# A change to a kernel

A Trainium2 kernel in raw Bass. Each change is traced through the code before it is run; then its result is given, and at the end why.

## The inputs

From the reference program:

~~~python
kernel_name = 'mk_xattn_ffn_d1_seqx_r4_6466b8'
~~~

The reference program's inputs, by name, type and shape:

~~~text
x: float32 [16, 128, 512]
ctx_2048: float32 [16, 128, 512]
L0_xattn_Wq: float32 [512, 512]
L0_xattn_Wk: float32 [128, 512]
L0_xattn_Wv: float32 [128, 512]
L0_xattn_Wfc: float32 [512, 512]
L0_xattn_bfc: float32 [512]
L0_ffn_w_gating: float32 [2, 512, 2048]
L0_ffn_w_linear: float32 [2048, 512]
~~~

## The kernel

This version passes the check below. Parts that the changes do not touch are left out, as marked.

~~~python
from contextlib import ExitStack
import concourse.bass as bass
from concourse import mybir
F32 = mybir.dt.float32
F32R = mybir.dt.float32r
F16 = mybir.dt.float16
BF16 = mybir.dt.bfloat16
FP8 = mybir.dt.float8e4
ALU = mybir.AluOpType
ACT = mybir.ActivationFunctionType
AX_X = mybir.AxisListType.X
AX_XY = mybir.AxisListType.XY
P = 128
D = 512
KT = D // P
BATCHES = 16
SEQ = 128
NB = 4
TOK = NB * SEQ
BLOCKS = BATCHES // NB
HEADS, GROUPS, HD = 32, 8, 16
HPG = HEADS // GROUPS
PAIRS = GROUPS // 2
HIDDEN = 2048
HT = HIDDEN // P
# ... lines 26 to 28 left out
TILES = NB * GROUPS
LAG = 3
PBUF = LAG + 1
VPARTS = 3
VW = VPARTS * HD + 1
UHEADS = 2 * HPG
USES = HEADS // UHEADS
CHUNK = 1024
MAX_ROWS = 4
SROWS = 96
W_KV, W_Q, W_FC, W_GATE, W_LIN = 0, 1, 3, 5, 5 + HT
CHUNKS = W_LIN + HT // 2
# ... lines 41 to 44 left out
W_SLOTS = 15
W_LAG = 4
W_BEFORE_MOVES = [(W_PLACES, 9), (9, 12), (12, W_SLOTS)]
W_AT_QUERY = [(5, 7), (7, 8), (8, 9), (9, 12)]
# ... lines 49 to 66 stand in the diff
        def sb(name, shape, dt):
            return ctx.enter_context(nc.sbuf_tensor(name, shape, dt))
        def shared(first, second):
            with ExitStack() as inner:
                a = [inner.enter_context(nc.sbuf_tensor(*s)) for s in first]
# ... lines 72 to 75 left out
        wk = sb("wk", [P, 2, KT, P], F32R)
        wv = sb("wv", [P, KT, 2, P], F32R)
        wq = sb("wq", [P, 2, KT, D], F32R)
        wfc = sb("wfc", [P, 2, KT, D], F32R)
        wgate8 = sb("wgate8", [P, HT, KT, 2, P], FP8)
        wlin8 = sb("wlin8", [P, HT, D], FP8)
        bias = sb("bias", [P, D], F32)
        ident = sb("ident", [P, P], F32)
# ... lines 84 to 86 left out
        stage2 = sb("stage2", [P, CHUNK], F32)
        xin = sb("xin", [P, NB, D], F32)
        x1 = sb("x1", [P, NB, D], F32)
        xn2 = sb("xn2", [P, D], F32)
        cin, khl = shared([("cin", [P, KT, TOK], F32)], [("khl", [P, 2, 2, TOK], F32R)])
        cq = sb("cq", [P, 2, KT, TOK], F32R)
        xT, p32, phi, plo = shared(
            [("xT", [P, 2, KT, TOK], F32R)],
            [("p32", [P, PBUF, TOK], F32), ("phi", [P, PBUF, TOK], F16), ("plo", [P, PBUF, TOK], F16)])
        parity = sb("parity", [P, 2], F32)
        spare = sb("spare", [P, 1], F32)
        xn, qs = shared([("xn", [P, NB, D], F32)], [("qs", [P, PAIRS, HPG, TOK], F32R)])
        ks = sb("ks", [P, PAIRS, 2, TOK], F32R)
        vt = sb("vt", [P, NB, GROUPS, VW], BF16)
# ... lines 101 to 107 stand in the diff
        orec = sb("orec", [P, 2, UHEADS], F32)
        ao = sb("ao", [P, D], F32)
        stage3, aoT = shared([("stage3", [P, CHUNK], F32)], [("aoT", [P, 2, KT, P], F32R)])
        x2T = sb("x2T", [P, KT, TOK], FP8)
        y = sb("y", [P, D], BF16)
        bn1 = sb("bn1", [P, NB, 6], F32)
        mv1 = sb("mv1", [P, NB, 2], F32)
        var1 = sb("var1", [P, NB], F32)
        rstd1 = sb("rstd1", [P, NB], F32)
        bn2 = sb("bn2", [P, 6], F32)
        mv2 = sb("mv2", [P, 2], F32)
        var2 = sb("var2", [P, 1], F32)
# ... lines 120 to 127 stand in the diff
        w_in = [sem(f"w_in{i}") for i in range(W_PLACES)]
        b_in = sem("b_in")
        k_stacked = sem("k_stacked")
        q_stacked = [sem(f"q_stacked{p}") for p in range(PAIRS)]
# ... lines 132 to 142 left out
        xT_done, xT_hi, xT_lo = sem("xT_done"), sem("xT_hi"), sem("xT_lo")
        k_done, k_hi, k_lo = sem("k_done"), sem("k_hi"), sem("k_lo")
# ... lines 145 to 148 left out
        s_done, max_ok, mhi_ok, mneg_ok, mT_done, mrow_ok = (
            sem("s_done"), sem("max_ok"), sem("mhi_ok"), sem("mneg_ok"), sem("mT_done"), sem("mrow_ok"))
        st_done, p32_ok, phi_ok, plo_ok = sem("st_done"), sem("p32_ok"), sem("phi_ok"), sem("plo_ok")
        pv_done, osum_ok, orec_ok, ao_ok = sem("pv_done"), sem("osum_ok"), sem("orec_ok"), sem("ao_ok")
        aoT_done, aoT_hi, aoT_lo, fc_done = sem("aoT_done"), sem("aoT_hi"), sem("aoT_lo"), sem("fc_done")
        x1_ok, stat2, mv2_ok, var2_ok, rstd2_ok, xn2_ok, x2T_done, x2T_ok = (
            sem("x1_ok"), sem("stat2"), sem("mv2_ok"), sem("var2_ok"), sem("rstd2_ok"), sem("xn2_ok"),
            sem("x2T_done"), sem("x2T_ok"))
# ... lines 157 to 159 left out
        lin_done, y_ok, out_ok = sem("lin_done"), sem("y_ok"), sem("out_ok")
        def tok(b):
            return slice(b * SEQ, (b + 1) * SEQ)
        def place_of(c):
            return c % W_PLACES if c < W_SLOTS else W_PLACES_LATE[c % len(W_PLACES_LATE)]
        def slot_chunk(n):
            c = W_SLOTS + n // 2
# ... lines 167 to 172 left out
                return x1[:, 2 * p - 4:2 * p - 2, :].rearrange("p b n -> p (b n)")
            return stage2[:, :] if p == 4 else stage3[:, :]
        def chunk_in(c):
# ... lines 176 to 183 stand in the diff
            def load_chunk(c):
                before = [e for e in range(c) if place_of(e) == place_of(c)]
                if before:
                    sp.wait_ge(w_used, before[-1] + 1)
                sp.dma_start(chunk_place(c), w_d[c]).then_inc(chunk_in(c)[0], 16)
            def stack_k(t):
                sp.wait_ge(k_lo, 2 * (t + 1))
                for pair in range(PAIRS):
                    for slot, part in enumerate((0, 0, 1)):
                        sp.dma_start(ks[32 * slot:32 * slot + 32, pair, :, :].bitcast(F32),
                                     khl[32 * pair:32 * pair + 32, part, :, :].bitcast(F32)).then_inc(k_stacked, 16)
            def stack_q(t):
                sp.wait_ge(q_lo, HPG * (t + 1))
                for pair in range(PAIRS):
                    for slot, part in enumerate((0, 1, 0)):
                        sp.dma_start(qs[32 * slot:32 * slot + 32, pair, :, :].bitcast(F32),
                                     cq[32 * pair:32 * pair + 32, part, :, :].bitcast(F32)).then_inc(q_stacked[pair], 16)
            def stack_max(t, i):
                sp.wait_ge(mrow_ok, NB * t + i + 1)
                n = PAIRS * HPG
                for r in range(MAX_ROWS):
                    sp.dma_start(qs[SROWS + r:SROWS + r + 1, :, :, tok(i)].rearrange("o a j k -> o (a j) k").bitcast(F32),
                                 mrow[r * n:(r + 1) * n, i % 2, :].bitcast(F32)).then_inc(m_stacked[i % 2], 16)
# ... lines 207 to 212 left out
            def residual_input(t, i):
                if not is_first(t):
                    sp.wait_ge(stored[i], 16 * t)
                elif i == 0:
                    sp.wait_ge(w_used, W_SLOTS)
                sp.dma_start(x1[:, i, :], x_d[t, i]).then_inc(x1_in[i], 16)
            def moves(t, last):
                first = is_first(t)
                for stage_n, stack in enumerate((stack_k, stack_q, lambda t: stack_max(t, 0))):
                    if first:
# ... lines 223 to 225 left out
                if not last:
                    sp.wait_ge(k_stacked, 16 * K_MOVES * (t + 1))
                    sp.dma_start(cin[:, :, :], ctx_d[t + 1]).then_inc(c_in, 16)
                    for b in range(NB):
                        next_input(t, b)
                for n in range(SLOTS):
# ... lines 232 to 239 stand in the diff
                        residual_input(t, i - 1)
                residual_input(t, NB - 1)
            for b in range(NB):
# ... lines 243 to 257 left out
        def _(pe):
            def three(out, a, b, first, last):
                pe.matmul(out, a[1], b[0], start=first, stop=False)
                pe.matmul(out, a[0], b[1], start=False, stop=False)
                return pe.matmul(out, a[0], b[0], start=False, stop=last)
            def project_k(t):
# ... lines 264 to 273 stand in the diff
                if not is_first(t):
                    pe.wait_ge(orec_ok, NB * USES * t)
                for b in range(NB):
                    out = O[b // 2][:, 2 * P * (b % 2):2 * P * (b % 2) + 2 * P]
                    for k in range(KT):
                        for part in (1, 0):
                            mm = pe.matmul(out, cq[:, part, k, tok(b)], wv[:, k, :, :].rearrange("p a n -> p (a n)"),
                                           start=k == 0 and part == 1, stop=k == KT - 1 and part == 0)
                    if b % 2:
# ... lines 283 to 302 stand in the diff
                    pe.wait_ge(q_lo, HPG * t + j - 1)
                for k in range(KT):
                    mm = three(A[j % 2][:, :], [wq[:, p, k, j * P:(j + 1) * P] for p in range(2)],
                               [xT[:, p, k, :] for p in range(2)], k == 0, k == KT - 1)
# ... lines 307 to 327 stand in the diff
                if g == 0:
                    pe.wait_ge(m_stacked[i % 2], 16 * MAX_ROWS * (NB // 2 * t + i // 2 + 1))
                    if is_first(t) and i == 0:
                        pe.wait_ge(sel_in, 1)
                if n >= 2:
                    pe.wait_ge(phi_ok, TILES * t + n - 1)
                pe.matmul(T[n % 2][:, :], ks[0:SROWS + MAX_ROWS, g // 2, g % 2, tok(i)],
                          qs[0:SROWS + MAX_ROWS, g // 2, :, tok(i)], start=True, stop=True).then_inc(st_done, 1)
            def weigh_values(t, n):
                i, g = divmod(n, GROUPS)
                m = n // 2
                pe.wait_ge(plo_ok, TILES * t + n + 1)
                if n == 0:
                    pe.wait_ge(v_ok, t + 1)
                if n % 2 == 0 and m >= 2:
                    pe.wait_ge(orec_ok, NB * USES * t + m - 1)
                for j in range(HPG):
# ... lines 345 to 347 left out
                    mm = pe.matmul(out, phi[:, n % PBUF, tok(j)], vt[:, i, g, :], start=False, stop=True)
                mm.then_inc(pv_done, 1)
            def turn_out(t, i, out=G[1]):
                pe.wait_ge(ao_ok, USES * (NB * t + i + 1))
                if i:
                    pe.wait_ge(x1_ok, NB * t + i)
                elif not is_first(t):
                    pe.wait_ge(ff_ok, HT * t)
                for k in range(KT):
                    mm = pe.transpose(out[:, k * P:(k + 1) * P], ao[:, k * P:(k + 1) * P], ident[:, :])
                mm.then_inc(aoT_done, 1)
            def project_out(t, i, lo=0, hi=KT, out=G[1]):
                if lo == 0:
                    pe.wait_ge(aoT_lo, NB * t + i + 1)
                    if is_first(t) and i == 0:
                        pe.wait_ge(w_used, W_FC + 2)
                for k in range(lo, hi):
                    mm = three(out[:, :], [aoT[:, p, k, :] for p in range(2)], [wfc[:, p, k, :] for p in range(2)],
# ... lines 366 to 376 stand in the diff
                for k in range(KT):
                    mm = pe.transpose((out or x2_bank[i])[:, k * P:(k + 1) * P], xn2[:, k * P:(k + 1) * P], ident[:, :])
                mm.then_inc(x2T_done, 1)
            turn = pe.alloc_register("turn")
            def in_register(value):
                if isinstance(value, int):
                    return value
                pe.reg_mov(turn, value)
                return turn
            def up_gate(f, u, step=None, lo=0, hi=NB):
                step = u if step is None else step
                cols = slice(lo * SEQ, hi * SEQ)
                count = in_register(HT * f + step if step else NB * f + hi)
                pe.wait_ge(w_used, W_LIN)
                pe.wait_ge(gate_ok if step else x2T_ok, count)
                if step and lo:
                    pe.wait_ge(x2T_ok, NB * f + hi)
                for k in range(KT):
                    mm = pe.matmul(G[0][:, cols], wgate8[:, u, k, 0, :], x2T[:, k, cols], start=k == 0, stop=k == KT - 1)
                mm.then_inc(gate_done, 1)
            def up_ff(f, u, step=None, lo=0, hi=NB):
                step = u if step is None else step
                cols = slice(lo * SEQ, hi * SEQ)
                if step:
                    count = in_register(HT * f + step)
                    pe.wait_ge(w_used, W_LIN)
                    pe.wait_ge(ff_ok, count)
                for k in range(KT):
                    mm = pe.matmul(G[1][:, cols], wgate8[:, u, k, 1, :], x2T[:, k, cols], start=k == 0, stop=k == KT - 1)
                mm.then_inc(ff_done, 1)
            def down(f, i, lo, hi, steps=HT, out=G[0]):
                if lo == hi:
                    return
                if lo == 0:
                    count = in_register(NB * f + i if i else HT * f + steps)
                    pe.wait_ge(w_used, CHUNKS)
                    pe.wait_ge(y_ok if i else act_ok, count)
                for h in range(lo, hi):
                    mm = pe.matmul(out[:, :], act8[:, h, tok(i)], wlin8[:, h, :], start=h == 0, stop=h == HT - 1)
                if hi == HT:
# ... lines 417 to 449 stand in the diff
                    if n < TILES:
# ... lines 451 to 474 stand in the diff
            step(BLOCKS - 1, True)
            f = BLOCKS - 1
            for step_n, (u, lo, hi) in enumerate(LAST_STEPS):
                up_gate(f, u, step_n, lo, hi)
                up_ff(f, u, step_n, lo, hi)
                if step_n == 0:
                    pe.wait_ge(mrow_ok, NB * BLOCKS)
                    turn_out(f, NB - 1, A[0])
                if step_n == 2:
                    project_out(f, NB - 1, out=A[0])
                if step_n == 5:
                    turn_x2(f, NB - 1, A[1])
            for i in range(NB):
                down(f, i, 0, HT, len(LAST_STEPS), G[i % 2])
        @block.scalar
        def _(act):
# ... lines 491 to 495 left out
            def context_hi(t, k):
                if k == 0:
                    act.wait_ge(c_in, 16 * (t + 1))
                    if not is_first(t):
                        for pair in range(PAIRS):
                            act.wait_ge(q_stacked[pair], 16 * Q_MOVES * t)
                act.copy(cq[:, 0, k, :], cin[:, k, :]).then_inc(c_hi, 1)
            def values_half(t):
                for h in range(2):
                    act.wait_ge(v_done, 2 * t + h + 1)
                    act.copy(vhalf[:, 2 * h:2 * h + 2, :],
                             O[h][:, :].rearrange("p (b a n) -> p b a n", b=2, a=2)[:, :, 1, :]).then_inc(v_half, 1)
            def values_hi(t):
                act.wait_ge(v_sum, 2 * t + 2)
                act.copy(vt[:, :, :, 0:HD], vsum[:, :, :].rearrange("p b (g d) -> p b g d", g=GROUPS)).then_inc(v_hi, 1)
            def values_mid(t):
                act.wait_ge(v_rest, t + 1)
                act.copy(vt[:, :, :, HD:2 * HD],
                         vrest[:, :, :].rearrange("p b (g d) -> p b g d", g=GROUPS)).then_inc(v_mid, 1)
            def xT_high(t, b):
# ... lines 516 to 522 stand in the diff
                    act.wait_ge(parity_ok, 1)
# ... lines 524 to 530 stand in the diff
            def max_rows(t, i):
                act.wait_ge(mT_done, NB * t + i + 1)
                act.copy(mrow[:, i % 2, :], A[0][0:64, 0:P]).then_inc(mrow_ok, 1)
            def weights(t, n):
                act.wait_ge(st_done, TILES * t + n + 1)
                if n >= PBUF:
                    act.wait_ge(plo_ok, TILES * t + n - PBUF + 1)
                act.activation(p32[:, n % PBUF, :], T[n % 2][:, :], ACT.Exp, scale=QUARTER).then_inc(p32_ok, 1)
                if n >= PBUF:
                    act.wait_ge(pv_done, TILES * t + n - PBUF + 1)
                act.activation(phi[:, n % PBUF, :], T[n % 2][:, :], ACT.Exp, scale=QUARTER).then_inc(phi_ok, 1)
            def out_hi(t, i, src=G[1]):
                if is_first(t) and i == 0:
# ... lines 544 to 552 stand in the diff
                cols = slice(lo * SEQ, hi * SEQ)
                b = step % 2
                act.wait_ge(gate_done, HT * f + step + 1)
                if step >= 2:
                    act.wait_ge(prod_ok, HT * f + step - 1)
                if step == 0:
                    act.wait_ge(v_ok, f + 2 if not (isinstance(f, int) and f == BLOCKS - 1) else BLOCKS)
                act.copy(gate[:, b, cols], G[0][:, cols]).then_inc(gate_ok, 1)
                act.wait_ge(ff_done, HT * f + step + 1)
                act.copy(ff[:, b, cols], G[1][:, cols]).then_inc(ff_ok, 1)
                act.wait_ge(gate_ok, HT * f + step + 1)
                act.activation(gate[:, b, cols], gate[:, b, cols], ACT.Gelu_apprx_tanh).then_inc(gelu_ok, 1)
            def down_out(f, i, src=G[0]):
# ... lines 566 to 568 left out
                act.copy(y[:, :], src[:, :]).then_inc(y_ok, 1)
# ... lines 570 to 577 left out
            def step(t, last):
                first = is_first(t)
                if first:
                    for k in range(KT):
                        context_hi(t, k)
                    for b in range(NB):
                        xT_high(t, b)
                    square_hi(W_Q, wq, 0)
                    square_hi(W_Q + 1, wq, 1)
                    keys_hi(t)
                    square_hi(W_FC, wfc, 0)
# ... lines 589 to 632 stand in the diff
            step(0, False)
            with act.Fori(1, BLOCKS - 1) as t:
# ... lines 635 to 637 left out
            for step_n, (u, lo, hi) in enumerate(LAST_STEPS):
                up_out(f, step_n, lo, hi)
                if step_n == 0:
                    out_hi(f, NB - 1, A[0])
                if step_n == 5:
                    x2_out(f, NB - 1, A[1])
            for i in range(NB):
                down_out(f, i, G[i % 2])
        @block.vector
        def _(dve):
            def low(dst, src, high):
                return dve.tensor_tensor(dst, src, high.bitcast(F32), ALU.subtract)
# ... lines 650 to 666 left out
            def chunk(c):
                if c < W_GATE:
                    square_lo(c, wfc, c - W_FC)
                else:
                    weight_fp8(c)
            def context_lo(t, k):
                dve.wait_ge(c_hi, KT * t + k + 1)
                low(cq[:, 1, k, :], cin[:, k, :], cq[:, 0, k, :]).then_inc(c_lo, 1)
            turn = dve.alloc_register("turn")
            def norm_stats(t, b):
                count = NB * t + b + 1
                dve.wait_ge(x_in[b], 16 * (t + 1))
                dve.bn_stats(bn1[:, b, :], xin[:, b, :]).then_inc(stat1, 1)
                if not isinstance(count, int):
                    dve.reg_mov(turn, count)
                    count = turn
                dve.wait_ge(consts, 1)
                dve.wait_ge(stat1, count)
                dve.bn_aggr(mv1[:, b, :], bn1[:, b, :]).then_inc(mv1_ok, 1)
                dve.wait_ge(mv1_ok, count)
                dve.tensor_scalar(var1[:, b:b + 1], mv1[:, b, 1:2], EPS, None, ALU.add).then_inc(var1_ok, 1)
            def norm_apply(t, b):
                dve.wait_ge(rstd1_ok, NB * t + b + 1)
                if b == 0 and not is_first(t):
                    dve.wait_ge(st_done, TILES * t)
                dve.tensor_scalar(xn[:, b, :], xin[:, b, :], mv1[:, b, 0:1], rstd1[:, b:b + 1],
                                  ALU.subtract, ALU.mult).then_inc(xn_ok, 1)
            def keys_lo(t):
                if is_first(t):
# ... lines 696 to 702 stand in the diff
                    dve.wait_ge(v_half, 2 * t + h + 1)
                    dve.tensor_tensor(vsum[:, 2 * h:2 * h + 2, :],
                                      O[h][:, :].rearrange("p (b a n) -> p b a n", b=2, a=2)[:, :, 0, :],
# ... lines 706 to 725 stand in the diff
                                         ALU.mult, ALU.subtract).then_inc(mneg_ok, 1)
            def sums(t, m):
                b = m % 2
                o = O[b][:, 0:UHEADS * VW].rearrange("p (h c) -> p h c", h=UHEADS)
                dve.wait_ge(pv_done, TILES * t + 2 * m + 2)
# ... lines 731 to 734 left out
            def divide(t, m):
                i, u = divmod(m, USES)
                b = m % 2
                if u == 0 and not (is_first(t) and i == 0):
                    dve.wait_ge(aoT_done, NB * t + i)
                dve.wait_ge(orec_ok, NB * USES * t + m + 1)
                dve.tensor_tensor(ao[:, u * P:(u + 1) * P].rearrange("p (h d) -> p h d", h=UHEADS),
                                  osum[:, b, :].rearrange("p (h d) -> p h d", h=UHEADS),
                                  orec[:, b, :].rearrange("p (h o) -> p h o", o=1).broadcast_to([P, UHEADS, HD]),
                                  ALU.mult).then_inc(ao_ok, 1)
            def out_lo(t, i, src=G[1]):
                dve.wait_ge(aoT_hi, NB * t + i + 1)
                low(aoT[:, 1, :, :], src[:, :].rearrange("p (k n) -> p k n", k=KT), aoT[:, 0, :, :]).then_inc(aoT_lo, 1)
            def residual(t, i, src=G[1]):
                dve.wait_ge(fc_done, NB * t + i + 1)
                dve.wait_ge(xb_ok, NB * t + i + 1)
                dve.tensor_tensor(x1[:, i, :], x1[:, i, :], src[:, :], ALU.add).then_inc(x1_ok, 1)
                dve.wait_ge(x1_ok, NB * t + i + 1)
                dve.bn_stats(bn2[:, :], x1[:, i, :]).then_inc(stat2, 1)
                dve.wait_ge(consts, 1)
                dve.wait_ge(stat2, NB * t + i + 1)
                dve.bn_aggr(mv2[:, :], bn2[:, :]).then_inc(mv2_ok, 1)
                dve.wait_ge(mv2_ok, NB * t + i + 1)
                dve.tensor_scalar(var2[:, :], mv2[:, 1:2], EPS, None, ALU.add).then_inc(var2_ok, 1)
            def norm2_apply(t, i):
                dve.wait_ge(rstd2_ok, NB * t + i + 1)
                dve.tensor_scalar(xn2[:, :], x1[:, i, :], mv2[:, 0:1], rstd2[:, 0:1],
                                  ALU.subtract, ALU.mult).then_inc(xn2_ok, 1)
            def product(f, step, lo=0, hi=NB):
                cols = slice(lo * SEQ, hi * SEQ)
                dve.wait_ge(gelu_ok, HT * f + step + 1)
                if step >= 2:
                    dve.wait_ge(act_ok, HT * f + step - 1)
                dve.tensor_tensor(prod[:, step % 2, cols], gate[:, step % 2, cols], ff[:, step % 2, cols],
                                  ALU.mult).then_inc(prod_ok, 1)
            def act_fp8(f, u, step=None, lo=0, hi=NB):
                step = u if step is None else step
                cols = slice(lo * SEQ, hi * SEQ)
                dve.wait_ge(w_used, CHUNKS)
                dve.wait_ge(prod_ok, HT * f + step + 1)
                dve.tensor_scalar(act8[:, u, cols], prod[:, step % 2, cols], FP8_MAX, -FP8_MAX, ALU.min, ALU.max,
                                  saturate=False).then_inc(act_ok, 1)
            def finish(f, i):
                dve.wait_ge(y_ok, NB * f + i + 1)
# ... lines 779 to 784 stand in the diff
                                      AX_XY, ALU.add).then_inc(parity_ok, 1)
                    for b in range(NB):
# ... lines 787 to 793 left out
                    for b in range(NB):
                        xT_low(t, b)
                    square_lo(W_Q, wq, 0)
                    square_lo(W_Q + 1, wq, 1)
                    keys_lo(t)
                    values_sum(t)
# ... lines 800 to 857 stand in the diff
                            norm_stats(t + 1, STATS_IN_SLOT[n])
                        if n in CONTEXT_IN_SLOT:
                            context_lo(t + 1, CONTEXT_IN_SLOT[n])
                        if n >= TILES:
# ... lines 862 to 869 stand in the diff
                weight_lo(W_KV, [(wk[:, 1, :, :], kv[0], wk[:, 0, :, :]), (wv[:, :, 1, :], kv[1], wv[:, :, 0, :])])
            step(0, False)
# ... lines 872 to 875 left out
            for step_n, (u, lo, hi) in enumerate(LAST_STEPS):
                product(f, step_n, lo, hi)
                act_fp8(f, u, step_n, lo, hi)
                if step_n == 0:
                    out_lo(f, NB - 1, A[0])
                if step_n == 2:
                    residual(f, NB - 1, A[0])
# ... lines 883 to 887 left out
        def _(pool):
# ... lines 889 to 906 left out
            def weights_lo(t, n):
                pool.wait_ge(phi_ok, TILES * t + n + 1)
# ... lines 909 to 915 left out
            def step(t, last):
                first = is_first(t)
                if first:
# ... lines 919 to 921 left out
                if not first:
                    norm2_rstd(t - 1, NB - 1)
                values_low(t)
                for n in range(SLOTS):
                    i, g = divmod(n, GROUPS)
                    if n < TILES:
# ... lines 928 to 934 stand in the diff
                add_bias(t, NB - 1)
            pool.memset(ident[:, :], 0.0).then_inc(filled, 1)
# ... lines 937 to 941 left out
            pool.affine_select(out=ident[:, :], in_=ident[:, :], compare_op=ALU.not_equal, fill=1.0, base=0,
                               pattern=[[-1, P]], channel_multiplier=1).then_inc(filled, 1)
            pool.wait_ge(filled, 3)
            rows = max_sel[SROWS:P, :, :]
# ... lines 946 to 956 left out
def kernel(**inputs):
# ... lines 958 to 964 left out
    wk = host("L0_xattn_Wk").T.reshape(KT, P, P).transpose(1, 0, 2)
# ... lines 966 to 985 left out
~~~

## The check

Each version is built for the chip and then run in the instruction-level simulator with its race detector on. The run must end, and the outputs must be finite and agree with the reference within bounds. A version can fail by a data race, a semaphore race, a deadlock, NaN or inf, wrong values, a read of memory that it has not written, or a refusal by the build. The simulator fills memory that was never written with NaN and refuses most reads of bytes that still belong to an earlier tile. The race detector takes semaphore waits and drains, with what follows from them, as order. Queue order serves between TensorE's matmuls and transposes, except in the row-tile case below; on another engine it does not order a compute instruction's write after an earlier compute instruction's read, whatever the distance. It also counts as data races, when nothing orders them, two engines on one PSUM bank and 32-partition quadrant, reads included; two matmuls from different row tiles of one tiling mode into one bank and quadrant; and two Pool instructions in which different Q7 cores both read or both write the same 16 partitions, the cores being counted from each operand's start partition. A wait on an engine's compute instruction covers its earlier compute instructions. Most reads of SBUF or PSUM bytes last written under another tensor's name are refused, padding included.

## Change 1, to the kernel above

~~~diff
--- before.py
+++ after.py
@@ -49,18 +49,43 @@
 SLOTS = TILES + LAG + 1
 K_MOVES = PAIRS * 3
 Q_MOVES = 3
-SCORES_BESIDE = {4: [(0, 0), (0, 1)], 5: [(0, 2), (0, 3)], 6: [(0, 4), (0, 5)], 7: [(0, 6), (0, 7)],
-                 10: [(1, 0)], 11: [(1, 1)], 12: [(1, 2)], 13: [(1, 3)], 14: [(1, 4)], 15: [(1, 5)]}
-SCORES_IN_SLOT = {0: (1, 6), 1: (1, 7)}
-SCORES_IN_SLOT.update({2 + s: (2, s) for s in range(GROUPS)})
-SCORES_IN_SLOT.update({11 + s: (3, s) for s in range(GROUPS)})
-MAX_BESIDE = 9
-MAX_IN_SLOT = {2: 1, 11: 2, 20: 3}
+SCORE_ORDER = {
+    True: [(b, 2 * pair + h) for pair in range(PAIRS) for b in range(2) for h in range(2)]
+    + [(b, s) for b in range(2, NB) for s in range(GROUPS)],
+    False: [(b, s) for b in range(NB) for s in range(GROUPS)],
+}
+BESIDE = {
+    True: {u: 2 for u in range(4, 16)},
+    False: {4: 2, 5: 2, 6: 2, 7: 2, 8: 0, 9: 0, 10: 1, 11: 1, 12: 2, 13: 2, 14: 2, 15: 2},
+}
+IN_SLOT = {
+    True: {n: 1 for n in (8, 9, 10, 11, 12, 13, 14, 15)},
+    False: {n: 1 for n in (0, 2, 3, 4, 6, 7, 9, 10, 11, 12, 13, 14, 15, 16)},
+}
+MAX_BESIDE = {True: 12, False: 9}
+MAX_IN_SLOT = {True: {2: 1, 11: 2, 20: 3}, False: {2: 1, 11: 2, 20: 3}}
+def score_table(first):
+    order, n, beside, in_slot, before = SCORE_ORDER[first], 0, {}, {}, {}
+    for u in range(HT):
+        if u == MAX_BESIDE[first]:
+            before[0] = n
+        k = BESIDE[first].get(u, 0)
+        beside[u] = order[n:n + k]
+        n += k
+    for slot in range(TILES):
+        if slot in MAX_IN_SLOT[first]:
+            before[MAX_IN_SLOT[first][slot]] = n
+        k = IN_SLOT[first].get(slot, 0)
+        in_slot[slot] = order[n:n + k]
+        n += k
+    assert n == TILES
+    return beside, in_slot, before
+SCORES = {first: score_table(first) for first in (True, False)}
 LAST_STEPS = ([(u, 0, NB - 1) for u in range(HT // 2)] + [(u, NB - 1, NB) for u in range(HT // 2)]
               + [(u, 0, NB) for u in range(HT // 2, HT)])
 CONTEXT_IN_SLOT = {20: 0, 22: 1, 28: 2, 30: 3}
 STATS_IN_SLOT = {23: 0, 25: 1, 27: 2, 31: 3}
-K_SLOT = TILES + 1
+K_SLOT = TILES
 def xattn_ffn_kernel(nc, x_d, ctx_d, w_d, bfc_d, out_d):
     ctx = ExitStack()
     with ctx:
@@ -101,7 +126,7 @@
         vhalf, vsum, vrest, gate, ff, prod = shared(
             [("vhalf", [P, NB, P], F32), ("vsum", [P, NB, P], F32), ("vrest", [P, NB, P], F32)],
             [("gate", [P, 2, TOK], BF16), ("ff", [P, 2, TOK], BF16), ("prod", [P, 2, TOK], BF16)])
-        mx = sb("mx", [P, 2, PAIRS, HPG], F32)
+        mx = sb("mx", [P, 2, 2, PAIRS, HPG], F32)
         mneg = sb("mneg", [P, P], F32R)
         mrow = sb("mrow", [64, 2, P], F32R)
         osum = sb("osum", [P, 2, P], F32)
@@ -120,8 +145,9 @@
         rstd2 = sb("rstd2", [P, 1], F32)
         bank = [ctx.enter_context(nc.psum_tensor(f"bank{i}", [P, D], F32)) for i in range(8)]
         A, T, O, G = bank[0:2], bank[2:4], bank[4:6], bank[6:8]
-        x_banks = [A[0], A[1], G[0], G[1]]
-        x2_bank = [A[1], A[1], T[1], G[1]]
+        x_bank = [T[0], G[0], A[1], T[1]]
+        k_bank = A[0]
+        x2_bank = [A[1], A[1], T[0], G[1]]
         x_in = [sem(f"x_in{b}") for b in range(NB)]
         x1_in = [sem(f"x1_in{b}") for b in range(NB)]
         c_in = sem("c_in")
@@ -176,8 +202,8 @@
             return w_in[place_of(c)], 16 * sum(place_of(e) == place_of(c) for e in range(c + 1))
         def is_first(t):
             return isinstance(t, int) and t == 0
-        def x_bank(t, b):
-            return x_banks[b] if is_first(t) else A[b % 2]
+        def position(t, i, s):
+            return SCORE_ORDER[is_first(t)].index((i, s))
         block = ctx.enter_context(nc.Block())
         @block.sync
         def _(sp):
@@ -232,8 +258,8 @@
                     i, g = divmod(n, GROUPS)
                     if first and slot_chunk(n):
                         load_chunk(slot_chunk(n))
-                    if n - 1 in MAX_IN_SLOT:
-                        stack_max(t, MAX_IN_SLOT[n - 1])
+                    if n - 1 in MAX_IN_SLOT[first]:
+                        stack_max(t, MAX_IN_SLOT[first][n - 1])
                     if g == 0 and i and not first:
                         store(t - 1, i - 1)
                     if g == 2 and 1 <= i < NB:
@@ -264,10 +290,10 @@
                 if is_first(t):
                     pe.wait_ge(w_used, W_KV + 1)
                 else:
-                    pe.wait_ge(phi_ok, TILES * t)
+                    pe.wait_ge(mrow_ok, NB * t)
                 for k in range(KT):
                     pe.wait_ge(c_lo, KT * t + k + 1)
-                    mm = three(T[0][:, :], [wk[:, p, k, :] for p in range(2)], [cq[:, p, k, :] for p in range(2)],
+                    mm = three(k_bank[:, :], [wk[:, p, k, :] for p in range(2)], [cq[:, p, k, :] for p in range(2)],
                                k == 0, k == KT - 1)
                 mm.then_inc(k_done, 1)
             def project_v(t):
@@ -283,20 +309,22 @@
                         mm.then_inc(v_done, 1)
             def turn_x(t, b):
                 pe.wait_ge(xn_ok, NB * t + b + 1)
-                if b == 0 and not is_first(t):
-                    pe.wait_ge(mrow_ok, NB * t)
-                if b == 1 and not is_first(t):
-                    pe.wait_ge(x2T_ok, NB * t - 2)
-                if b >= 2 and not is_first(t):
-                    pe.wait_ge(xT_lo, NB * t + b - 1)
+                if not is_first(t):
+                    if b == 0 or b == 3:
+                        pe.wait_ge(phi_ok, TILES * t)
+                    elif b == 1:
+                        pe.wait_ge(y_ok, NB * (t - 1))
+                    elif b == 2:
+                        pe.wait_ge(x2T_ok, NB * t - 2)
                 if is_first(t) and b == 0:
                     pe.wait_ge(consts, 1)
                 for k in range(KT):
-                    mm = pe.transpose(x_bank(t, b)[:, k * P:(k + 1) * P], xn[:, b, k * P:(k + 1) * P], ident[:, :])
+                    mm = pe.transpose(x_bank[b][:, k * P:(k + 1) * P], xn[:, b, k * P:(k + 1) * P], ident[:, :])
                 mm.then_inc(xT_done, 1)
             def project_q(t, j):
                 if j == 0:
                     pe.wait_ge(xT_lo, NB * t + NB)
+                    pe.wait_ge(k_lo, 2 * (t + 1))
                     if is_first(t):
                         pe.wait_ge(w_used, W_Q + 2)
                 if j >= 2:
@@ -307,21 +335,23 @@
                 mm.then_inc(q_done, 1)
             def scores(t, i, s):
                 pair, j0 = s // 2, 2 * (s % 2)
-                n = GROUPS * i + s
+                n = position(t, i, s)
                 if n == 0:
                     pe.wait_ge(k_stacked, 16 * K_MOVES * (t + 1))
                 if i == 0 and s % 2 == 0:
                     pe.wait_ge(q_stacked[pair], 16 * Q_MOVES * (t + 1))
                 if n >= 2:
                     pe.wait_ge(max_ok, TILES * t + n - 1)
-                if i and s == 1:
-                    pe.wait_ge(mrow_ok, NB * t + i)
+                for turned, before in SCORES[is_first(t)][2].items():
+                    if before <= n < before + 2 and n % 2:
+                        pe.wait_ge(mrow_ok, NB * t + turned + 1)
                 for j in range(2):
-                    mm = pe.matmul(A[(s + 1) % 2][:, 2 * SEQ * j:2 * SEQ * (j + 1)], qs[0:SROWS, pair, j0 + j, tok(i)],
+                    mm = pe.matmul(A[(n + 1) % 2][:, 2 * SEQ * j:2 * SEQ * (j + 1)], qs[0:SROWS, pair, j0 + j, tok(i)],
                                    ks[0:SROWS, pair, :, tok(i)], start=True, stop=True)
                 mm.then_inc(s_done, 1)
             def turn_max(t, i):
                 pe.wait_ge(mneg_ok, NB * t + i + 1)
+                pe.wait_ge(max_ok, TILES * t + SCORES[is_first(t)][2][i])
                 pe.transpose(A[0][:, 0:P], mneg[:, :].bitcast(F32), ident[:, :]).then_inc(mT_done, 1)
             def scores_t(t, n):
                 i, g = divmod(n, GROUPS)
@@ -366,11 +396,13 @@
                                k == 0, k == KT - 1)
                 if hi == KT:
                     mm.then_inc(fc_done, 1)
-            def turn_x2(t, i, out=None):
+            def turn_x2(t, i, out=None, last=False):
                 if i == 0:
                     pe.wait_ge(max_ok, TILES * (t + 1) - 1)
                 elif i == 1:
                     pe.wait_ge(x2T_ok, NB * t + 1)
+                elif i == 2 and not last:
+                    pe.wait_ge(xT_lo, NB * (t + 1) + 1)
                 elif i == 2:
                     pe.wait_ge(phi_ok, TILES * (t + 1))
                 pe.wait_ge(xn2_ok, NB * t + i + 1)
@@ -417,33 +449,34 @@
                     mm.then_inc(lin_done, 1)
             def step(t, last):
                 first = is_first(t)
+                beside, in_slot, _ = SCORES[first]
                 if first:
                     for b in range(NB):
                         turn_x(t, b)
                     project_k(t)
                     project_v(t)
                 else:
-                    turn_x(t, 1)
+                    turn_x(t, 2)
+                    turn_x(t, 3)
+                    project_v(t)
                     turn_out(t - 1, NB - 1)
-                    turn_x(t, 2)
-                    project_v(t)
-                    turn_x(t, 3)
-                    project_out(t - 1, NB - 1)
+                    turn_x2(t - 1, NB - 2)
                 for j in range(HPG):
                     project_q(t, j)
-                    if j == 1 and not first:
+                    if j == 0 and not first:
+                        project_out(t - 1, NB - 1)
+                    if j == 2 and not first:
                         turn_x2(t - 1, NB - 1)
                 for u in range(HT):
-                    beside = SCORES_BESIDE.get(u, [])
                     if not first:
                         up_gate(t - 1, u)
-                    if u == MAX_BESIDE:
+                    if u == MAX_BESIDE[first]:
                         turn_max(t, 0)
-                    for i, s in beside[:1]:
+                    for i, s in beside[u][:1]:
                         scores(t, i, s)
                     if not first:
                         up_ff(t - 1, u)
-                    for i, s in beside[1:]:
+                    for i, s in beside[u][1:]:
                         scores(t, i, s)
                 for n in range(SLOTS):
                     i, g = divmod(n, GROUPS)
@@ -451,24 +484,27 @@
                         scores_t(t, n)
                     if not first and n < TILES:
                         down(t - 1, i, *(LIN_PIECES if i else LIN_PIECES_FIRST)[g])
-                    if n in MAX_IN_SLOT:
-                        turn_max(t, MAX_IN_SLOT[n])
-                    if n in SCORES_IN_SLOT:
-                        scores(t, *SCORES_IN_SLOT[n])
+                    if n in MAX_IN_SLOT[first]:
+                        turn_max(t, MAX_IN_SLOT[first][n])
+                    for b, s in in_slot.get(n, []):
+                        scores(t, b, s)
                     if 0 <= n - LAG < TILES:
                         weigh_values(t, n - LAG)
-                    if g == 4 and 1 <= i < NB:
+                    if g == 5 and 1 <= i < NB:
                         turn_out(t, i - 1)
-                    if g == 6 and 1 <= i < NB:
-                        project_out(t, i - 1, 0, KT // 2)
-                    if g == 7 and 1 <= i < NB:
-                        project_out(t, i - 1, KT // 2, KT)
-                    if g == 3 and i >= 2:
+                    if g < 2 and i >= 2:
+                        project_out(t, i - 2, g * KT // 2, (g + 1) * KT // 2)
+                    if g == 5 and 2 <= i < NB:
                         turn_x2(t, i - 2)
-                    if n == K_SLOT and not last:
-                        project_k(t + 1)
-                if not last:
-                    turn_x(t + 1, 0)
+                    if not last:
+                        if n == K_SLOT:
+                            project_k(t + 1)
+                        if n == TILES + 1:
+                            turn_x(t + 1, 0)
+                        if n == TILES + 3:
+                            turn_x(t + 1, 1)
+                if last:
+                    turn_x2(t, NB - 2, last=True)
             step(0, False)
             with pe.Fori(1, BLOCKS - 1) as t:
                 step(t, False)
@@ -516,7 +552,7 @@
                 act.wait_ge(xT_done, NB * t + b + 1)
                 if b == 0 and not is_first(t):
                     act.wait_ge(pv_done, TILES * t)
-                act.copy(xT[:, 0, :, tok(b)], x_bank(t, b)[:, :].rearrange("p (k n) -> p k n", k=KT)).then_inc(xT_hi, 1)
+                act.copy(xT[:, 0, :, tok(b)], x_bank[b][:, :].rearrange("p (k n) -> p k n", k=KT)).then_inc(xT_hi, 1)
             def keys_hi(t):
                 act.wait_ge(k_done, t + 1)
                 if is_first(t):
@@ -524,7 +560,7 @@
                 if not is_first(t):
                     act.wait_ge(k_stacked, 16 * K_MOVES * t)
                 for a in range(2):
-                    act.activation(khl[:, 0, a, :], T[0][:, :], ACT.Identity, scale=parity[:, a:a + 1]).then_inc(k_hi, 1)
+                    act.activation(khl[:, 0, a, :], k_bank[:, :], ACT.Identity, scale=parity[:, a:a + 1]).then_inc(k_hi, 1)
             def queries_hi(t, j):
                 act.wait_ge(q_done, HPG * t + j + 1)
                 act.copy(cq[:, 0, j, :], A[j % 2][:, :]).then_inc(q_hi, 1)
@@ -544,9 +580,14 @@
                     act.wait_ge(w_used, W_SLOTS)
                 act.wait_ge(aoT_done, NB * t + i + 1)
                 act.copy(aoT[:, 0, :, :], src[:, :].rearrange("p (k n) -> p k n", k=KT)).then_inc(aoT_hi, 1)
+            turn = act.alloc_register("turn")
             def x2_out(t, i, src=None):
+                count = NB * t + i + 1
+                if not isinstance(count, int):
+                    act.reg_mov(turn, count)
+                    count = turn
                 act.wait_ge(consts, 1)
-                act.wait_ge(x2T_done, NB * t + i + 1)
+                act.wait_ge(x2T_done, count)
                 act.activation(x2T[:, :, tok(i)], (src or x2_bank[i])[:, :].rearrange("p (k n) -> p k n", k=KT), ACT.Copy,
                                saturate=False).then_inc(x2T_ok, 1)
             def up_out(f, step, lo=0, hi=NB):
@@ -589,44 +630,49 @@
                     square_hi(W_FC + 1, wfc, 1)
                     values_half(t)
                 else:
-                    xT_high(t, 1)
+                    xT_high(t, 2)
+                    xT_high(t, 3)
+                    values_half(t)
                     out_hi(t - 1, NB - 1)
-                    xT_high(t, 2)
-                    values_half(t)
-                    xT_high(t, 3)
+                    x2_out(t - 1, NB - 2)
                 values_hi(t)
                 values_mid(t)
                 if not first:
                     act.activation(spare[:, :], parity[:, 0:1], ACT.Gelu_apprx_tanh)
                 for j in range(HPG):
                     queries_hi(t, j)
-                    if j == 1 and not first:
+                    if j == 2 and not first:
                         x2_out(t - 1, NB - 1)
                 if first:
                     select_rows()
                 for u in range(HT):
                     if not first:
                         up_out(t - 1, u)
-                    if u == MAX_BESIDE:
+                    if u == MAX_BESIDE[first]:
                         max_rows(t, 0)
                 for n in range(SLOTS):
                     i, g = divmod(n, GROUPS)
-                    if n in MAX_IN_SLOT:
-                        max_rows(t, MAX_IN_SLOT[n])
-                    if g == 5 and 1 <= i < NB:
+                    if n in MAX_IN_SLOT[first]:
+                        max_rows(t, MAX_IN_SLOT[first][n])
+                    if g == 6 and 1 <= i < NB:
                         out_hi(t, i - 1)
                     if n < TILES:
                         weights(t, n)
-                    if g == 6 and not first:
+                    if g == 6 and not first and i < NB:
                         down_out(t - 1, i)
-                    if g == 3 and i >= 2:
+                    if g == 5 and 2 <= i < NB:
                         x2_out(t, i - 2)
                     if n in CONTEXT_IN_SLOT and not last:
                         context_hi(t + 1, CONTEXT_IN_SLOT[n])
-                    if n == K_SLOT and not last:
-                        keys_hi(t + 1)
-                if not last:
-                    xT_high(t + 1, 0)
+                    if not last:
+                        if n == K_SLOT:
+                            keys_hi(t + 1)
+                        if n == TILES + 1:
+                            xT_high(t + 1, 0)
+                        if n == TILES + 3:
+                            xT_high(t + 1, 1)
+                if last:
+                    x2_out(t, NB - 2)
             half = KT * P
             weight_hi(W_KV, [(wk[:, 0, :, :], chunk_place(W_KV)[:, 0:half].rearrange("p (k n) -> p k n", k=KT)),
                              (wv[:, :, 0, :], chunk_place(W_KV)[:, half:2 * half].rearrange("p (k n) -> p k n", k=KT))])
@@ -696,7 +742,7 @@
                     dve.wait_ge(parity_ok, 1)
                 dve.wait_ge(k_hi, 2 * (t + 1))
                 for a in range(2):
-                    dve.scalar_tensor_tensor(khl[:, 1, a, :], T[0][:, :], parity[:, a:a + 1], khl[:, 0, a, :].bitcast(F32),
+                    dve.scalar_tensor_tensor(khl[:, 1, a, :], k_bank[:, :], parity[:, a:a + 1], khl[:, 0, a, :].bitcast(F32),
                                              ALU.mult, ALU.subtract).then_inc(k_lo, 1)
             def values_sum(t):
                 for h in range(2):
@@ -706,20 +752,23 @@
                                       vhalf[:, 2 * h:2 * h + 2, :], ALU.add).then_inc(v_sum, 1)
             def xT_low(t, b):
                 dve.wait_ge(xT_hi, NB * t + b + 1)
-                low(xT[:, 1, :, tok(b)], x_bank(t, b)[:, :].rearrange("p (k n) -> p k n", k=KT),
+                low(xT[:, 1, :, tok(b)], x_bank[b][:, :].rearrange("p (k n) -> p k n", k=KT),
                     xT[:, 0, :, tok(b)]).then_inc(xT_lo, 1)
             def queries_lo(t, j):
                 dve.wait_ge(q_hi, HPG * t + j + 1)
                 low(cq[:, 1, j, :], A[j % 2][:, :], cq[:, 0, j, :]).then_inc(q_lo, 1)
             def maxima(t, i, s):
                 pair, j0 = s // 2, 2 * (s % 2)
-                dve.wait_ge(s_done, TILES * t + GROUPS * i + s + 1)
-                dve.tensor_reduce(mx[:, :, pair, j0:j0 + 2].rearrange("p a j -> p j a"),
-                                  A[(s + 1) % 2][:, :].rearrange("p (j a k) -> p j a k", j=2, a=2),
+                n = position(t, i, s)
+                dve.wait_ge(s_done, TILES * t + n + 1)
+                dve.tensor_reduce(mx[:, i % 2, :, pair, j0:j0 + 2].rearrange("p a j -> p j a"),
+                                  A[(n + 1) % 2][:, :].rearrange("p (j a k) -> p j a k", j=2, a=2),
                                   AX_X, ALU.max).then_inc(max_ok, 1)
             def negated(t, i):
-                flat = mx[:, :, :, :].rearrange("p a r j -> p (a r j)")
-                dve.wait_ge(max_ok, TILES * t + GROUPS * (i + 1))
+                flat = mx[:, i % 2, :, :, :].rearrange("p a r j -> p (a r j)")
+                dve.wait_ge(max_ok, TILES * t + position(t, i, GROUPS - 1) + 1)
+                if i or not is_first(t):
+                    dve.wait_ge(mT_done, NB * t + i)
                 dve.tensor_scalar(mneg[:, 0:HEADS], flat, NEG, None, ALU.mult).then_inc(mhi_ok, 1)
                 dve.wait_ge(mhi_ok, NB * t + i + 1)
                 dve.scalar_tensor_tensor(mneg[:, HEADS:2 * HEADS], flat, NEG, mneg[:, 0:HEADS].bitcast(F32),
@@ -779,6 +828,7 @@
                 dve.tensor_tensor(x1[:, i, :], x1[:, i, :], y[:, :], ALU.add).then_inc(out_ok, 1)
             def step(t, last):
                 first = is_first(t)
+                beside, in_slot, _ = SCORES[first]
                 if first:
                     dve.wait_ge(consts, 1)
                     dve.tensor_reduce(parity[:, :], ident[:, :].rearrange("p (k a d) -> p a k d", k=PAIRS, a=2),
@@ -800,58 +850,61 @@
                     chunk(W_FC)
                     chunk(W_FC + 1)
                 else:
-                    xT_low(t, 1)
+                    xT_low(t, 2)
+                    xT_low(t, 3)
+                    values_sum(t)
                     out_lo(t - 1, NB - 1)
-                    xT_low(t, 2)
-                    values_sum(t)
-                    xT_low(t, 3)
-                    residual(t - 1, NB - 1)
                 for j in range(HPG):
                     queries_lo(t, j)
                     if first:
                         for c in range(*W_AT_QUERY[j]):
                             chunk(c)
                     elif j == 0:
+                        residual(t - 1, NB - 1)
+                    elif j == 1:
                         norm2_apply(t - 1, NB - 1)
                 for u in range(HT):
-                    beside = SCORES_BESIDE.get(u, [])
-                    for i, s in beside[:1]:
+                    for i, s in beside[u][:1]:
                         maxima(t, i, s)
                     if u and not first:
                         product(t - 1, u - 1)
                         act_fp8(t - 1, u - 1)
-                    for i, s in beside[1:]:
+                    for i, s in beside[u][1:]:
                         maxima(t, i, s)
-                    if beside and beside[-1] == (0, GROUPS - 1):
+                    if (0, GROUPS - 1) in beside[u]:
                         negated(t, 0)
-                        if first:
-                            for c in range(W_AT_QUERY[-1][1], W_SLOTS):
-                                chunk(c)
+                    if first and u == HT - 1:
+                        for c in range(W_AT_QUERY[-1][1], W_SLOTS):
+                            chunk(c)
+                    if u == HT - 1:
+                        negated(t, 1)
                 if not first:
                     product(t - 1, HT - 1)
                     act_fp8(t - 1, HT - 1)
                 for n in range(SLOTS):
                     i, g = divmod(n, GROUPS)
                     m, odd = divmod(n - LAG - 2, 2)
-                    if g == 2 and i >= 2:
+                    if g == 4 and i >= 2:
                         norm2_apply(t, i - 2)
-                    dividing = not odd and 0 <= m < NB * USES
-                    if dividing:
+                    summing = not odd and 0 <= m < NB * USES
+                    if summing:
                         sums(t, m)
-                    if n in SCORES_IN_SLOT:
-                        b, s = SCORES_IN_SLOT[n]
+                    for b, s in in_slot.get(n, []):
                         maxima(t, b, s)
-                    if dividing:
+                    if summing and m % USES:
                         divide(t, m)
-                    if n in SCORES_IN_SLOT and s == GROUPS - 1:
-                        negated(t, b)
+                    if g == 6 and i < NB:
+                        divide(t, m)
+                    for b in range(NB):
+                        if (b, GROUPS - 1) in in_slot.get(n, []):
+                            negated(t, b)
                     if first and slot_chunk(n - W_LAG):
                         chunk(slot_chunk(n - W_LAG))
                     if g == 7 and not first:
                         finish(t - 1, i)
-                    if g == 5 and 1 <= i < NB:
+                    if g == 6 and 1 <= i < NB:
                         out_lo(t, i - 1)
-                    if g == 0 and i >= 2:
+                    if g == 2 and i >= 2:
                         residual(t, i - 2)
                     if not last:
                         if n in STATS_IN_SLOT:
@@ -862,8 +915,11 @@
                             norm_apply(t + 1, n - TILES)
                         if n == K_SLOT + 1:
                             keys_lo(t + 1)
-                if not last:
-                    xT_low(t + 1, 0)
+                        if n == TILES + 2:
+                            xT_low(t + 1, 0)
+                        if n == TILES + 3:
+                            xT_low(t + 1, 1)
+                norm2_apply(t, NB - 2)
             half = KT * P
             kv = [chunk_place(W_KV)[:, h * half:(h + 1) * half].rearrange("p (k n) -> p k n", k=KT) for h in range(2)]
             def keys_values_lo():
@@ -928,7 +984,7 @@
                         weights_lo(t, n)
                     if g == 4 and 1 <= i < NB:
                         add_bias(t, i - 1)
-                    if g == 0 and i >= 2:
+                    if g == 2 and i >= 2:
                         norm2_rstd(t, i - 2)
                     if n in STATS_IN_SLOT and not last:
                         norm_rstd(t + 1, STATS_IN_SLOT[n])
~~~

### Trace

1. Hunks in order.
- Tables: `SCORE_ORDER`, `BESIDE`, `IN_SLOT`, `MAX_BESIDE`, `MAX_IN_SLOT` and `score_table` replace the old maps; `K_SLOT` moves from 33 to 32.
- `mx` gains a dimension of 2, 128 bytes more per partition.
- Banks: `x_bank` becomes T[0], G[0], A[1], T[1]; `k_bank` is A[0]; `x2_bank[2]` is T[0].
- `position(t, i, s)` replaces `GROUPS * i + s`.
- SP: `stack_max` goes by `MAX_IN_SLOT[first]`.
- PE: `project_k`, `turn_x`, `project_q`, `scores`, `turn_max` and `turn_x2` get new banks and waits; `step` is reordered.
- ACT: bank names, a register in `x2_out`, reordered `step`.
- DVE: `maxima` and `negated` index `mx` by `i % 2`; `negated` waits `mT_done`; `step` is reordered, including where `negated` is called.
- Pool: `norm2_rstd` moves to g == 2.

2. Table sums. TILES = 32, SLOTS = 32 + 3 + 1 = 36, HT = 16. True: 12 entries of 2 give 24 beside, and 8 slots of 1 give 8, total 32. False: beside is 8 + 0 + 2 + 8 = 18, slots 14, total 32. The `assert n == TILES` holds for both.

3. First-block order. For True, positions 0 to 15 interleave batches 0 and 1 by pair: (0,0), (0,1), (1,0), (1,1), and so on; (0,7) is position 13 and (1,7) is 15. Positions 16 to 23 are (2,0) to (2,7), and 24 to 31 are (3,0) to (3,7). Step u = 4 + k carries positions 2k and 2k + 1: u = 10 carries 12 and 13, u = 11 carries 14 and 15, u = 12 to 15 carry 16 to 23. Slots 8 to 15 carry 24 to 31. `before` is {0: 16, 1: 24, 2: 27, 3: 32}.

4. First-block banks: does A[0] or A[1] get reused early? `project_k(0)` writes A[0]; `project_q` now has `pe.wait_ge(k_lo, 2 * (t + 1))`, so the DVE's last read of A[0] precedes j = 0. A[1] holds `turn_x(0, 2)`, and `pe.wait_ge(xT_lo, NB * t + NB)` covers it. T[0], T[1] and G[0] are released by that same wait. The scores at n = 0 write A[1] and wait on `q_stacked`, whose moves follow `q_lo`. Nothing is open here.

5. `turn_max(0, 0)` at u = 12 writes A[0] after `max_ok` >= 16, so position 15, the last use of A[0], has been reduced. Position 16 writes A[1]. Position 17 writes A[0] and is odd within 16 <= n < 18, so it waits `mrow_ok` >= 1, which ACT gives after reading A[0]. Position 25 waits `mrow_ok` >= 2 likewise.

6. `mx` reuse: (2,0) writes `mx[:, 0]`, which `negated(0, 0)` read. Is the write ordered after that read? `maxima(0, 2, 0)` waits `s_done` >= 17; that matmul is queued on PE behind `turn_max(0, 0)`, which waits `mneg_ok` >= 1, raised by the second instruction of `negated(0, 0)`. The read is complete by then. The mneg rewrite in `negated(0, 1)` waits `mT_done` >= 1. Both are ordered.

7. Who calls `negated` in block 0? There are four batches, so four calls are needed: `mneg_ok` rises once per call. The DVE lines are:
- `if (0, GROUPS - 1) in beside[u]: negated(t, 0)`, true at u = 10.
- `if u == HT - 1: negated(t, 1)`, at u = 15.
- `for b in range(NB): if (b, GROUPS - 1) in in_slot.get(n, []): negated(t, b)`.
For True the slots hold only (3,0) to (3,7), so the last loop fires once, at n = 15, with b = 3. The pair (2,7) is position 23, in `beside[15]`, and no beside line tests batch 2. `negated(0, 2)` appears nowhere. The hunk shows this part of the DVE step whole, from `for u in range(HT)` to the end of the slot loop, so no unseen line can hold the call.

8. For False: (2,7) is position 23. The beside part ends at 18, so (2,2) to (2,7) are in slots 0, 2, 3, 4, 6, 7, and slot 7 triggers `negated(t, 2)`; (3,7) in slot 16 triggers `negated(t, 3)`. The later blocks have all four calls; only the first lacks one.

9. Following the lack through. PE in block 0: `turn_max(0, 0)` waits `mneg_ok` >= 1, met. `turn_max(0, 1)` at slot 2 waits `mneg_ok` >= 2, met by `negated(0, 1)`, and `max_ok` >= 24, met by the maxima beside u = 15. Slots 8, 9 and 10 issue positions 24, 25 and 26. At slot 11, `turn_max(0, 2)` runs `pe.wait_ge(mneg_ok, NB * t + i + 1)`, that is >= 3. The count is 2.

10. Can the third increment come from `negated(0, 3)`? It sits at DVE slot 15, which first needs `maxima(0, 3, 7)`: `s_done` >= 32. PE is stopped at slot 11 with `s_done` at 27, so DVE already stops in slot 11 at `maxima` of position 27, which wants `s_done` >= 28. Even beyond that, `negated(0, 3)` waits `mT_done` >= 3, which only `turn_max(0, 2)` can give, and `mhi_ok` >= 4 with just three increments. No path remains. ACT stops at `max_rows(0, 2)` on `mT_done` >= 3, and SP at `stack_max(0, 2)` on `mrow_ok` >= 3.

11. Does another fault come before slot 11? The moved `divide` at g == 6: n = 6 gives n - LAG - 2 = 1, so m = 0, the unit summed at n = 5. Then `sums(0, 2)` at n = 9 rewrites `osum[:, 0]`, which `divide(0, 0)` read at n = 6; lines 731 to 734, which may wait on `ao_ok`, are left out, so nothing is claimed there. `turn_out(0, 0)` falls at slot 13, never reached. Operand legality: the new `mx` slices stay SBUF outputs, and the DVE reads one PSUM input in each moved instruction. `act.alloc_register("turn")` has the same form as the PE and DVE ones.

12. Weighing. The missing `negated(0, 2)` stops PE in the first block on every schedule; it needs no timing. The re-banked accesses traced before it are ordered by printed waits. Faults in later blocks cannot be met first. The forecast is that the run stops, with PE waiting on `mneg_ok` >= 3 and DVE, ACT and SP waiting behind it.

Verdict before the run: it deadlocks (chance of passing: 3 in 100).

### Result

The version deadlocked.

~~~text
DeadlockException: Deadlock detected!
simulate(): machine quiescent with 16 timeline(s) still parked — deadlock:
  core 0 I-145: parked on SemWait { wait: SyncWait { sync_type: semaphore, id: 162, ant_name: Some("mrow_ok"), wait_mode: sem_ge_imm, wait_value: Some(3), wait_reg: None }, receive_overhead_ns: 0 }
  core 0 I-3770: parked on SemWait { wait: SyncWait { sync_type: semaphore, id: 161, ant_name: Some("mT_done"), wait_mode: sem_ge_imm, wait_value: Some(3), wait_reg: None }, receive_overhead_ns: 8 }
  core 0 I-5109: parked on SemWait { wait: SyncWait { sync_type: semaphore, id: 157, ant_name: Some("s_done"), wait_mode: sem_ge_imm, wait_value: Some(28), wait_reg: None }, receive_overhead_ns: 7 }
[cut]
~~~

## Trying a fix

Steps 7 and 9 found this: `negated(0, 2)` is never called. The printed rows, `mrow_ok` >= 3, `mT_done` >= 3 and `s_done` >= 28, are its waiters; the message is cut before any `mneg_ok` row. The repair supplies that call before slot 11, at slot 7 as in later blocks.

~~~diff
--- before.py
+++ after.py
@@ -899,4 +899,6 @@
                         if (b, GROUPS - 1) in in_slot.get(n, []):
                             negated(t, b)
+                    if first and n == GROUPS - 1:
+                        negated(t, 2)
                     if first and slot_chunk(n - W_LAG):
                         chunk(slot_chunk(n - W_LAG))
~~~

At slot 7 `max_ok` >= 24 already holds, and `mT_done` >= 2 comes from PE slot 2, which needs no DVE slot. `mhi_ok` and `mneg_ok` then reach 3, so `turn_max(0, 2)` runs and `negated(0, 3)` follows in order. The `mx` and `mneg` rewrites keep printed waits. The remaining risk is a fault hidden behind slot 11: the moved `divide`, the block-boundary banks, or a wait in a left-out line. The printed ones traced appear ordered. Chance of passing: 83 in 100.

The patched version passed the check.

The run confirms in the simulator that the call at slot 7 completes block 0 and that its waits can be met; nothing was run on a chip. The patch cures the fault and gives up no part of the change. It fixes slot 7 by number, so a new `IN_SLOT` or `MAX_IN_SLOT` needs that slot checked again. The run does not show that slot 7 is the only slot that would do.

## Why change 1 failed

A wait on a semaphore that rises by 1 per call, as `mneg_ok` does, needs as many increments as its count, so each batch whose maxima are turned needs its own `negated` call in each block. The rule rests on the code's counts. Before the change one pair of tables, `SCORES_BESIDE` and `SCORES_IN_SLOT`, served all blocks: batch 0 ended beside the steps and batches 1 to 3 ended in `SCORES_IN_SLOT`, so the two triggers together met all four. A chip would hang too (not run); the Trainium skill's "Debugging Trainium Hangs" names unsatisfiable semaphore waits as a usual cause.

The trace in hindsight. The forecast was right. Step 7 decided it by counting the calls against four batches, and the waits that step 10 derived for DVE, ACT and SP appear in the message. Two side remarks are not exact, and the forecast rests on neither. Step 11 says that the DVE reads one PSUM input in each moved instruction, but the moved `divide` and `norm2_apply` read only SBUF, so at most one is what holds. Step 7 says that one hunk shows the DVE slot loop to its end, but that hunk stops at `if n in STATS_IN_SLOT:`; the rest stands in the listing and in the next hunk, and none of it calls `negated`.

Step 11 left the reuse of `osum` open because lines 731 to 734 are left out. The first run stopped before it could settle that for later slots; the patched version keeps the same `divide` lines and passed the check, which settles it for the simulator only. The PE wait on `mneg_ok` in step 12 is not in the printed part of the message.

To carry over. When a schedule table moves work between two loops, and a per-batch call is triggered by finding an entry in one loop's table, count that call for every batch under each table and compare the count with the waits on its semaphore.
